# A change to a kernel

A Trainium2 kernel in Tile. Each change is traced through the code before it is run; then its result is given, and at the end why.

## The inputs

The reference program's inputs, by name, type and shape:

~~~text
L0_attn_x: float32 [16, 256, 256]
L0_attn_wq_codes: float32 [256, 2048]
L0_attn_wq_scales: float32 [8, 2048]
L0_attn_bq: float32 [2048]
L0_attn_wk_codes: float32 [256, 2048]
L0_attn_wk_scales: float32 [8, 2048]
L0_attn_bk: float32 [2048]
L0_attn_wv_codes: float32 [256, 2048]
L0_attn_wv_scales: float32 [8, 2048]
L0_attn_bv: float32 [2048]
L0_attn_wo_codes: float32 [2048, 256]
L0_attn_wo_scales: float32 [64, 256]
L0_attn_bo: float32 [256]
L0_ffn_gate_weight: float32 [64, 256]
L0_ffn_Wg: float32 [64, 176, 256]
L0_ffn_Wu: float32 [64, 176, 256]
L0_ffn_Wd: float32 [64, 256, 176]
L0_ffn_Sg: float32 [352, 256]
L0_ffn_Su: float32 [352, 256]
L0_ffn_Sd: float32 [256, 352]
~~~

## The kernel

This version passes the check below.

~~~python
import math
from contextlib import ExitStack
import concourse.bass as bass
import concourse.tile as tile
from concourse import mybir
from concourse._compat import with_exitstack
from concourse.masks import make_identity, make_upper_triangular
F32 = mybir.dt.float32
F32R = mybir.dt.float32r
I32 = mybir.dt.int32
U32 = mybir.dt.uint32
AF = mybir.ActivationFunctionType
ALU = mybir.AluOpType
AX = mybir.AxisListType
PSUM = bass.MemoryType.PSUM
P = 128
B, S, D = 16, 256, 256
NH, HD = 16, 128
FEAT = NH * HD
T = B * S
NC = T // P
DC = D // P
QB = 32
HPG = 4
NPC = NH // HPG
E, M, CAP, K = 64, 176, 96, 6
NG, TG, GS = 8, 3, 8
MH = M // 2
MS = 352
EPS = 1e-5
SC = 1.0 / math.sqrt(HD)
FLOOR = -87.3
EG = 4
CG = 4
MS_CH = [(0, 128), (128, 128), (256, 96)]
RW = D + 16
ME, MW = D + 1, D + 1 + K
EWB = 5
NY = 3
EY = 44
SG0 = NC // CG // 2
LOW = 0xFFF
BARRIER = (2, 2, 0, 1, 2, 3, 2, 1)
MANT = 0x7FFFFF
@with_exitstack
def block_kernel(ctx, tc, x, wq, sq, wk, sk, wv, sv, wo, so, bqk, bv, bo, gateT, wg, wu, wd, sgT, suT, sdT, out):
    nc = tc.nc
    x_v = x.rearrange("(c p) d -> p c d", p=P)
    out_v = out.rearrange("(c p) d -> p c d", p=P)
    dram = ctx.enter_context(tc.tile_pool(name="dram", bufs=1, space=bass.MemoryType.DRAM))
    h_d = dram.tile([T, D], F32, name="h_d")
    hT_d = dram.tile([P, NC // CG, DC, CG * P], F32, name="hT_d")
    ovT_d = dram.tile([E, T], F32, name="ovT_d")
    buf_d = dram.tile([E * CAP, RW], F32, name="buf_d")
    y_ds = [dram.tile([T, D], F32, name=f"y{i}_d") for i in range(NY)]
    keep = ctx.enter_context(tc.tile_pool(name="keep", bufs=1))
    xs = keep.tile([P, NC, D], F32, name="xs")
    lastt = keep.tile([P, E], F32, name="lastt")
    ident = keep.tile([P, P], F32, name="ident")
    eps_t = keep.tile([P, 1], F32, name="eps_t")
    nc.vector.memset(eps_t, EPS)
    make_identity(nc, ident)
    def layer_stats(pool, src, n, tag, out):
        st = pool.tile([P, n, 6], F32, tag=f"{tag}st", name=f"{tag}st")
        mv = pool.tile([P, n, 2], F32, tag=f"{tag}mv", name=f"{tag}mv")
        for c in range(n):
            nc.vector.bn_stats(st[:, c, :], src[:, c, :])
            nc.vector.bn_aggr(mv[:, c, :], st[:, c, :])
            if c == 1 and n > 2:
                yield
        sd = pool.tile([P, n], F32, tag=f"{tag}sd", name=f"{tag}sd")
        rs = pool.tile([P, n], F32, tag=f"{tag}rs", name=f"{tag}rs")
        nc.scalar.activation(sd, mv[:, :, 1], AF.Sqrt, bias=eps_t)
        nc.vector.reciprocal(rs, sd)
        out[:] = mv, rs
        yield
    def attention(split):
        wt = F32R if split else F32
        nm_ = "a" if split else "b"
        ph1, ph0 = ExitStack(), ExitStack()
        rc = ph0.enter_context(tc.tile_pool(name="rc" + nm_, bufs=1, side="right"))
        psm = ph0.enter_context(tc.tile_pool(name="psm" + nm_, bufs=2, side="right", space=PSUM, reuse_waits="tile"))
        rt = None
        wp = ph1.enter_context(tc.tile_pool(name="wp" + nm_, bufs=1))
        cp = ph1.enter_context(tc.tile_pool(name="cp" + nm_, bufs=1))
        at = ph1.enter_context(tc.tile_pool(name="at" + nm_, bufs=2))
        ps = ph1.enter_context(tc.tile_pool(name="ps" + nm_, bufs=2, space=PSUM))
        tri0 = rc.tile([P, P], F32, name="tri0")
        make_upper_triangular(nc, tri0, diag=False)
        tri = rc.tile([P, P], F32R, name="tri")
        nc.vector.tensor_copy(tri, tri0)
        ones = rc.tile([P, P], F32R, name="ones")
        nc.vector.tensor_scalar(ones, tri0, 0.0, 1.0, ALU.mult, ALU.add)
        iota = rc.tile([P, E], F32, name="iota")
        nc.gpsimd.iota(iota, [[1, E]], base=0, channel_multiplier=0, allow_small_or_imprecise_dtypes=True)
        base = rc.tile([P, E], F32, name="base")
        nc.gpsimd.iota(base, [[CAP, E]], base=1, channel_multiplier=0, allow_small_or_imprecise_dtypes=True)
        tokid = rc.tile([P, NC], F32, name="tokid")
        nc.gpsimd.iota(tokid, [[P, NC]], base=0, channel_multiplier=1, allow_small_or_imprecise_dtypes=True)
        toki = rc.tile([P, NC], I32, name="toki")
        nc.gpsimd.iota(toki, [[P, NC]], base=0, channel_multiplier=1)
        far = rc.tile([P, 1], F32, name="far")
        nc.gpsimd.iota(far, [[0, 1]], base=8192, channel_multiplier=8192, allow_small_or_imprecise_dtypes=True)
        nc.vector.memset(lastt, 0.0)
        run = rc.tile([P, E], F32, name="run")
        nc.vector.memset(run, 0.0)
        stage = ExitStack()
        wk2 = stage.enter_context(tc.tile_pool(name="wk2" + nm_, bufs=2, side="right"))
        NR = HPG * P // QB
        under = wk2.tile([NR, HPG * P], F32, tag="sb", name="under", bufs=2)
        nc.gpsimd.iota(under, [[1, HPG * P]], base=0, channel_multiplier=-QB, allow_small_or_imprecise_dtypes=True)
        sel = wk2.tile([NR, HPG, P], wt, name="sel", bufs=1)
        from0 = wk2.tile([NR, HPG * P], F32, tag="scale", name="from0", bufs=4)
        nc.vector.tensor_scalar(from0, under, 0.0, None, ALU.is_ge)
        nc.vector.scalar_tensor_tensor(
            sel.rearrange("r k p -> r (k p)"), under, float(QB), from0, ALU.is_lt, ALU.mult
        )
        zero = cp.tile([P, 256], F32, name="zero")
        empty = cp.tile([CAP, RW], F32, name="empty")
        nc.gpsimd.memset(empty[:, D:RW], 0.0)
        nc.gpsimd.iota(empty[:, D : D + 1].bitcast(I32), [[0, 1]], base=T, channel_multiplier=1)
        nc.gpsimd.memset(empty[:, ME : ME + K], -1.0)
        FW = HPG * HD
        views = {
            "wq": (wq.rearrange("(c p) f -> p c f", p=P), sq),
            "wk": (wk.rearrange("(c p) f -> p c f", p=P), sk),
            "wv": (wv.rearrange("(c p) f -> p c f", p=P), sv),
            "wo": (wo.rearrange("(h p) d -> p h d", p=P), so),
        }
        ws, fetched = {}, {}
        def piece_of(nm, j):
            codes, scales = views[nm]
            if nm == "wo":
                return codes[:, j * HPG : (j + 1) * HPG, :], scales[j * NR : (j + 1) * NR, :]
            return codes[:, :, j * FW : (j + 1) * FW], scales[:, j * FW : (j + 1) * FW]
        def fetch(nm, j):
            codes, scales = piece_of(nm, j)
            a, f = codes.shape[1] // 2, codes.shape[2]
            s = wk2.tile([NR, FW], F32, tag="scale", name=f"s{nm}{j}", bufs=4)[0 : scales.shape[0], 0:f]
            nc.sync.dma_start(s, scales)
            cs = []
            for i in range(2):
                c = wk2.tile([P, a, f], F32, tag="codes", name=f"c{nm}{j}_{i}", bufs=7)
                nc.sync.dma_start(c, codes[:, i * a : (i + 1) * a, :])
                cs.append(c.rearrange("p a f -> p (a f)"))
            fetched[nm, j] = cs, s
        def make_piece(nm, j, on_path):
            n, f = (HPG, D) if nm == "wo" else (DC, FW)
            ws[nm, j] = wp.tile([P, n, f], wt, tag=f"{nm}{j}", name=f"{nm}{j}")
            w = ws[nm, j].rearrange("p a f -> p (a f)")
            cs, s = fetched.pop((nm, j))
            r = s.shape[0]
            if split:
                sr = wk2.tile([NR, FW], F32R, tag="sr", name=f"sr{nm}{j}", bufs=1)[0:r, 0:f]
                nc.scalar.copy(sr, s)
                s = sr
            for i in range(2):
                half = slice(i * FW, (i + 1) * FW)
                pb = psm.tile([P, FW], F32, tag="misc", name=f"sp{nm}{j}_{i}")
                for k in range(n // 2):
                    nc.tensor.matmul(
                        pb[:, k * f : (k + 1) * f], lhsT=sel[0:r, i * (n // 2) + k, :], rhs=s, start=True, stop=True
                    )
                if on_path:
                    nc.vector.tensor_mul(w[:, half], cs[i], pb)
                else:
                    sb = wk2.tile([P, FW], F32, tag="sb", name=f"sb{nm}{j}_{i}", bufs=2)
                    nc.scalar.copy(sb, pb)
                    nc.gpsimd.tensor_mul(w[:, half], cs[i], sb)
        with tc.manual_schedule(engines={mybir.EngineType.SP}):
            nc.sync.dma_start(xs[:, 0:2, :], x_v[:, 0:2, :])
            first = ["wq", "wk", "wv"]
            for nm in first:
                fetch(nm, 0)
            bqk_t = cp.tile([P, NH, 2], F32, name="bqk_t")
            nc.scalar.dma_start(bqk_t, bqk)
            bv_t = cp.tile([P, NH], F32, name="bv_t")
            nc.scalar.dma_start(bv_t, bv)
            later = [(HPG * (j - 1) + i, nm, j) for j in range(1, NPC) for i, nm in enumerate(("wv", "wq", "wk"))]
            later += [(HPG * (NPC - 1) + j, "wo", j) for j in range(NPC)]
            for n, (_, nm, j) in enumerate(later):
                fetch(nm, j)
                if n == 2:
                    nc.sync.dma_start(xs[:, 2:8, :], x_v[:, 2:8, :])
            for c in range(8, NC, 8):
                nc.sync.dma_start(xs[:, c : c + 8, :], x_v[:, c : c + 8, :])
            bo_t = rc.tile([P, D], F32, name="bo_t")
            nc.sync.dma_start(bo_t, bo.partition_broadcast(P))
            gate_t = rc.tile([P, DC, E], F32, name="gate_t")
            last_in = nc.sync.dma_start(gate_t, gateT.rearrange("(c p) e -> p c e", p=P))
        if split:
            bits = cp.tile([P, FW], I32, name="bits")
            nc.vector.memset(bits, 0)
            sc_bits = cp.tile([P, 4, P], I32, name="sc_bits")
            with tc.issue_after(last_in.ins):
                for i, sv_ in enumerate((sq, sk, sv, so)):
                    nc.sync.dma_start(
                        sc_bits[:, i, :].bitcast(F32), sv_.rearrange("a b -> (a b)").rearrange("(p f) -> p f", p=P)
                    )
        def parts_of(pool, shape, tag, name, bufs):
            if not split:
                return [pool.tile(shape, F32, tag=tag, name=name, bufs=bufs)]
            return [pool.tile(shape, F32R, tag=f"{tag}{i}", name=f"{name}_{i}", bufs=bufs) for i in range(2)]
        def clear_slots():
            with tc.issue_after(marks[-1].ins):
                nc.vector.memset(empty[:, 0:D], 0.0)
            nc.sync.dma_start(buf_d.rearrange("(e c) d -> c e d", c=CAP), empty.unsqueeze(1).to_broadcast([CAP, E, RW]))
        def clear_sums(i):
            with tc.issue_after(marks[-1].ins):
                nc.vector.memset(zero, 0.0)
            r0 = 0 if i else SG0 * CG * P
            n = (T - r0) // P
            nc.sync.dma_start(
                y_ds[i][r0:T].rearrange("(p r) d -> p r d", p=P), zero.unsqueeze(1).to_broadcast([P, n, D])
            )
        in_mv = cp.tile([P, NC, 2], F32, name="in_mv")
        in_rs = cp.tile([P, NC], F32, name="in_rs")
        in_done = [0]
        def in_stats(c0, n, finish=True):
            for c in range(c0, c0 + n):
                st = at.tile([P, 6], F32, tag="inst", name=f"inst{c}")
                nc.vector.bn_stats(st, xs[:, c, :])
                nc.vector.bn_aggr(in_mv[:, c, :], st)
            if finish:
                done = slice(in_done[0], c0 + n)
                in_done[0] = c0 + n
                nc.scalar.activation(in_rs[:, done], in_mv[:, done, 1], AF.Sqrt, bias=eps_t)
                nc.vector.reciprocal(in_rs[:, done], in_rs[:, done])
        xnT = {}
        def norm_in(b):
            xn = at.tile([P, 2, D], F32, tag="xn", name=f"xn{b}")
            for c in range(2):
                n = 2 * b + c
                nc.vector.tensor_scalar(
                    xn[:, c, :], xs[:, n, :], in_mv[:, n, 0:1], in_rs[:, n : n + 1], ALU.subtract, ALU.mult
                )
            pt = psm.tile([P, DC, S], F32, tag="misc", name=f"xnp{b}")
            for dc in range(DC):
                for c in range(2):
                    nc.tensor.transpose(pt[:, dc, c * P : (c + 1) * P], xn[:, c, dc * P : (dc + 1) * P], ident)
            xnT[b] = parts_of(at, [P, DC, S], "xnT", f"xnT{b}", 2)
            nc.scalar.copy(xnT[b][0], pt)
            if split:
                nc.vector.tensor_tensor(xnT[b][1], pt, xnT[b][0].bitcast(F32), ALU.subtract)
        vs = {}
        def project_v(b, j, c):
            if c == 0:
                vs[b, j] = at.tile([P, 2, FW], F32, tag="v", name=f"v{b}_{j}", bufs=2)
            pv = psm.tile([P, FW], F32, tag="misc", name=f"pv{b}_{j}_{c}")
            terms = [(x, dc) for dc in range(DC) for x in xnT[b]]
            for i, (x, dc) in enumerate(terms):
                nc.tensor.matmul(
                    pv, lhsT=x[:, dc, c * P : (c + 1) * P], rhs=ws["wv", j][:, dc, :],
                    start=i == 0, stop=i == len(terms) - 1,
                )
            nc.scalar.copy(vs[b, j][:, c, :], pv)
        qks, pexp, pT, oT = {}, {}, {}, {}
        marks = []
        def project_qk(b, h):
            j, o = h // HPG, (h % HPG) * HD
            pq = ps.tile([P, 2, S], F32, tag="qk", name=f"pq{b}_{h}")
            for m, w in enumerate((ws["wq", j], ws["wk", j])):
                terms = [(x, dc) for dc in range(DC) for x in xnT[b]]
                for i, (x, dc) in enumerate(terms):
                    nc.tensor.matmul(
                        pq[:, m, :], lhsT=w[:, dc, o : o + HD], rhs=x[:, dc, :],
                        start=i == 0, stop=i == len(terms) - 1,
                    )
            qk = at.tile([P, 2, S], F32, tag="qk", name=f"qk{b}_{h}", bufs=3)
            marks[0:] = [nc.vector.tensor_tensor(qk, pq, bqk_t[:, h, :].unsqueeze(2).to_broadcast([P, 2, S]), ALU.add)]
            qks[b, h] = qk
        def scores(b, h):
            qk = qks.pop((b, h))
            sc = ps.tile([P, 2, S], F32, tag="sc", name=f"sc{b}_{h}")
            for c in range(2):
                nc.tensor.matmul(sc[:, c, :], lhsT=qk[:, 0, c * P : (c + 1) * P], rhs=qk[:, 1, :], start=True, stop=True)
            nm = at.tile([P, 2], F32, tag="nm", name=f"nm{b}_{h}")
            nc.vector.tensor_reduce(nm, sc, AX.X, ALU.max, negate=True)
            nms = at.tile([P, 2], F32, tag="nms", name=f"nms{b}_{h}")
            nc.vector.tensor_scalar_mul(nms, nm, SC)
            pe = at.tile([P, 2, S], F32, tag="pe", name=f"pe{b}_{h}", bufs=3)
            ssum = at.tile([P, 2], F32, tag="ssum", name=f"ssum{b}_{h}")
            for c in range(2):
                nc.scalar.activation(
                    pe[:, c, :], sc[:, c, :], AF.Exp, bias=nms[:, c : c + 1], scale=SC, accum_out=ssum[:, c : c + 1]
                )
            rs = at.tile([P, 2], F32, tag="rsum", name=f"rsum{b}_{h}")
            nc.vector.reciprocal(rs, ssum)
            for c in range(2):
                nc.vector.tensor_scalar_mul(pe[:, c, :], pe[:, c, :], rs[:, c : c + 1])
            pexp[b, h] = pe
        def turn(b, h):
            pe = pexp.pop((b, h))
            pt = ps.tile([P, 2, S], F32, tag="pt", name=f"pt{b}_{h}", bufs=1)
            for kc in range(2):
                for c in range(2):
                    nc.tensor.transpose(pt[:, kc, c * P : (c + 1) * P], pe[:, c, kc * P : (kc + 1) * P], ident)
            pT[b, h] = at.tile([P, 2, S], F32, tag="pT", name=f"pT{b}_{h}")
            nc.scalar.copy(pT[b, h], pt)
        def weigh(b, h):
            if h == 0:
                oT[b] = parts_of(at, [P, NH, S], "oT", f"oT{b}", 1)
            t = pT.pop((b, h))
            v, o = vs[b, h // HPG], (h % HPG) * HD
            po = ps.tile([P, S], F32, tag="o", name=f"po{b}_{h}", bufs=1)
            for kc in range(2):
                nc.tensor.matmul(po, lhsT=v[:, kc, o : o + HD], rhs=t[:, kc, :], start=kc == 0, stop=kc == 1)
            nc.vector.tensor_scalar_add(oT[b][0][:, h, :], po, bv_t[:, h : h + 1])
            if split:
                nc.vector.scalar_tensor_tensor(
                    oT[b][1][:, h, :], po, bv_t[:, h : h + 1], oT[b][0][:, h, :].bitcast(F32), ALU.add, ALU.subtract
                )
        att = {}
        def project_out(b):
            g = b // 2
            if b % 2 == 0:
                att[g] = rt.tile([P, CG, D], F32, tag="att", name=f"att{g}", bufs=1)
            o = oT.pop(b)
            for c in range(2):
                pp = psm.tile([P, D], F32, tag="misc", name=f"pp{b}_{c}")
                terms = [(x, h) for h in range(NH) for x in o]
                for i, (x, h) in enumerate(terms):
                    nc.tensor.matmul(
                        pp, lhsT=x[:, h, c * P : (c + 1) * P], rhs=ws["wo", h // HPG][:, h % HPG, :],
                        start=i == 0, stop=i == len(terms) - 1,
                    )
                nc.vector.tensor_tensor(att[g][:, (b % 2) * 2 + c, :], pp, bo_t, ALU.add)
        def last_tokens():
            pl = psm.tile([E, P], F32, tag="misc", name="lastp")
            nc.tensor.transpose(pl, lastt, ident)
            lf = rt.tile([E, 1], F32, name="lf")
            nc.vector.tensor_reduce(lf, pl, AX.X, ALU.max)
            li = rt.tile([E, 1], I32, name="li")
            nc.vector.tensor_copy(li, lf)
            hl = rt.tile([E, D], F32, name="hl")
            nc.gpsimd.indirect_dma_start(
                out=hl, out_offset=None, in_=h_d[:, :],
                in_offset=bass.IndirectOffsetOnAxis(ap=li[:, 0:1], axis=0),
                bounds_check=T - 1, oob_is_err=False,
            )
            hls.append(hl)
        hls = []
        def put_last():
            ins = nc.gpsimd.dma_start(buf_d.rearrange("(e c) d -> e c d", c=CAP)[:, CAP - 1, 0:D], hls[0])
            tc.declare_no_dep(ins.ins, group="scatter" + nm_, reason="the scatters fill no last slot")
            tc.add_to_no_dep_group("scatter" + nm_, ins.ins)
        def route(c0, n):
            g, c1 = c0 // CG, c0 % CG
            final = c0 + n == NC
            mid = c0 + n <= NC - CG
            fine = c0 + n <= NC - 2 * CG
            def halves():
                for c in range(0, n, 2):
                    yield range(c, c + 2)
            def tile_of(*shape, dt=F32, tag, bufs=1):
                t = rt.tile([P, CG * shape[0], *shape[1:]], dt, tag=tag, name=f"{tag}{c0}", bufs=bufs)
                return t[:, 0 : n * shape[0]]
            a = att[g][:, c1 : c1 + n, :]
            out = []
            for _ in layer_stats(rt, a, n, "n2", out):
                if mid:
                    yield
            mv, rs = out
            for cs in halves():
                for c in cs:
                    nc.vector.tensor_scalar(
                        a[:, c, :], a[:, c, :], mv[:, c, 0:1], rs[:, c : c + 1], ALU.subtract, ALU.mult
                    )
                if fine:
                    yield
            x1 = xs[:, c0 : c0 + n, :]
            nc.vector.tensor_add(x1, x1, a)
            yield
            h = tile_of(1, RW, tag="h", bufs=2)
            out = []
            for _ in layer_stats(rt, x1, n, "n3", out):
                if mid:
                    yield
            mv, rs = out
            for cs in halves():
                for c in cs:
                    nc.vector.tensor_scalar(
                        h[:, c, 0:D], x1[:, c, :], mv[:, c, 0:1], rs[:, c : c + 1], ALU.subtract, ALU.mult
                    )
                if fine and cs[0] == 0:
                    yield
            nc.gpsimd.dma_start(h_d.rearrange("(c p) d -> p c d", p=P)[:, c0 : c0 + n, :], h[:, :, 0:D])
            nc.vector.tensor_copy(h[:, :, D].bitcast(I32), toki[:, c0 : c0 + n])
            nc.vector.memset(h[:, :, MW + K : RW], 0.0)
            yield
            hT = rt.tile([P, DC, CG * P], F32, tag="hT", name=f"hT{c0}")[:, :, 0 : n * P]
            for dc in range(DC):
                pt = psm.tile([P, n * P], F32, tag="misc", name=f"hp{c0}_{dc}")
                for c in range(n):
                    nc.tensor.transpose(pt[:, c * P : (c + 1) * P], h[:, c, dc * P : (dc + 1) * P], ident)
                nc.scalar.copy(hT[:, dc, :], pt)
            nc.scalar.dma_start(hT_d[:, g, :, c1 * P : (c1 + n) * P], hT)
            yield
            pl = psm.tile([P, n, E], F32, tag="misc", name=f"pl{c0}")
            for c in range(n):
                for dc in range(DC):
                    nc.tensor.matmul(
                        pl[:, c, :], lhsT=hT[:, dc, c * P : (c + 1) * P], rhs=gate_t[:, dc, :],
                        start=dc == 0, stop=dc == DC - 1,
                    )
            mx = tile_of(1, tag="mx")
            nc.vector.tensor_reduce(mx, pl, AX.X, ALU.max)
            z = tile_of(1, E, tag="z")
            nc.vector.tensor_tensor(z, pl, mx.unsqueeze(2).to_broadcast([P, n, E]), ALU.subtract)
            ez = tile_of(1, E, tag="ez")
            nc.scalar.activation(ez, z, AF.Exp)
            yield
            gm = tile_of(1, NG, tag="gm")
            nc.vector.tensor_reduce(gm, z.rearrange("p c (g s) -> p c g s", s=GS), AX.X, ALU.max)
            gv = tile_of(1, 8, tag="gv")
            gi = tile_of(1, 8, dt=U32, tag="gi")
            for cs in halves():
                for c in cs:
                    nc.vector.max(gv[:, c, :], gm[:, c, :])
                    nc.vector.max_index(gi[:, c, :], gv[:, c, :], gm[:, c, :])
                if fine:
                    yield
            gf = tile_of(1, TG, tag="gf")
            nc.vector.tensor_copy(gf, gi[:, :, 0:TG])
            go = tile_of(1, TG, NG, tag="go")
            nc.vector.tensor_tensor(
                go, iota[:, 0:NG].unsqueeze(1).unsqueeze(1).to_broadcast([P, n, TG, NG]),
                gf.unsqueeze(3).to_broadcast([P, n, TG, NG]), ALU.is_equal,
            )
            gk = tile_of(1, NG, tag="gk")
            nc.vector.tensor_reduce(gk, go.rearrange("p c k g -> p c g k"), AX.X, ALU.add)
            gb = tile_of(1, NG, tag="gb")
            nc.vector.tensor_scalar(gb, gk, -FLOOR, FLOOR, ALU.mult, ALU.add)
            if fine:
                yield
            key = tile_of(1, E, tag="key")
            key4 = key.rearrange("p c (g s) -> p (c g) s", s=GS)
            nc.vector.scalar_tensor_tensor(
                key4, z.rearrange("p c (g s) -> p (c g) s", s=GS), FLOOR,
                gk.rearrange("p c g -> p (c g)").unsqueeze(2).to_broadcast([P, n * NG, GS]), ALU.max, ALU.mult,
            )
            nc.vector.tensor_tensor(
                key4, key4, gb.rearrange("p c g -> p (c g)").unsqueeze(2).to_broadcast([P, n * NG, GS]), ALU.add
            )
            yield
            kv = tile_of(1, 8, tag="kv")
            ki = tile_of(1, 8, dt=U32, tag="ki")
            for cs in halves():
                for c in cs:
                    nc.vector.max(kv[:, c, :], key[:, c, :])
                    nc.vector.max_index(ki[:, c, :], kv[:, c, :], key[:, c, :])
                if fine:
                    yield
            k2 = tile_of(2, tag="k2")
            nc.vector.tensor_copy(k2.rearrange("p (c k) -> p c k", k=2), ki[:, :, K:8])
            oh = tile_of(2, E, tag="oh")
            nc.vector.tensor_tensor(
                oh, iota.unsqueeze(1).to_broadcast([P, n * 2, E]), k2.unsqueeze(2).to_broadcast([P, n * 2, E]), ALU.is_equal
            )
            oh4 = oh.rearrange("p (c k) e -> p c k e", k=2)
            if fine:
                yield
            for c in range(n):
                nc.vector.match_replace(key[:, c, :], kv[:, c, :], key[:, c, :], 1.0)
            if fine:
                yield
            mk = tile_of(1, E, dt=F32R, tag="mk")
            mkf = mk.bitcast(F32)
            nc.vector.scalar_tensor_tensor(mk, key, 0.5, oh4[:, :, 0, :], ALU.is_ge, ALU.subtract)
            nc.vector.tensor_tensor(mk, mkf, oh4[:, :, 1, :], ALU.subtract)
            if not final:
                yield
            runs = rt.tile([P, CG + 1, E], F32R, tag="runs", name=f"runs{c0}")
            nc.vector.tensor_copy(runs[:, 0, :], run)
            for c in range(n):
                nc.vector.tensor_add(runs[:, c + 1, :], runs[:, c, :].bitcast(F32), mkf[:, c, :])
                nc.vector.scalar_tensor_tensor(
                    lastt, mkf[:, c, :], tokid[:, c0 + c : c0 + c + 1], lastt, ALU.mult, ALU.max
                )
                if fine and c == 1:
                    yield
            nc.vector.tensor_copy(run, runs[:, n, :].bitcast(F32))
            pp = psm.tile([P, n, E], F32, tag="misc", name=f"pos{c0}")
            nc.tensor.matmul(pp, lhsT=ones, rhs=runs[:, 0:n, :], start=True, stop=False)
            nc.tensor.matmul(pp, lhsT=tri, rhs=mk, start=False, stop=True)
            pos = tile_of(1, E, tag="key")
            nc.scalar.copy(pos, pp)
            if final:
                last_tokens()
            ek = tile_of(1, 8, tag="ek")
            nc.scalar.activation(ek, kv, AF.Exp)
            zs = tile_of(1, tag="zs")
            nc.vector.tensor_reduce(zs, ez, AX.X, ALU.add)
            zr = tile_of(1, tag="zr")
            nc.vector.reciprocal(zr, zs)
            nc.vector.tensor_tensor(
                h[:, :, MW : MW + K], ek[:, :, 0:K], zr.unsqueeze(2).to_broadcast([P, n, K]), ALU.mult
            )
            nc.vector.tensor_copy(h[:, :, ME : ME + K], ki[:, :, 0:K])
            yield
            low = tile_of(1, E, tag="low")
            nc.vector.scalar_tensor_tensor(low, pos, float(CAP - 1), mkf, ALU.is_lt, ALU.mult)
            num = tile_of(1, E, tag="z")
            nc.vector.tensor_tensor(num, pos, base.unsqueeze(1).to_broadcast([P, n, E]), ALU.add)
            nc.vector.tensor_tensor(num, num, low, ALU.mult)
            if fine:
                yield
            sv = tile_of(1, 8, tag="sv")
            for c in range(n):
                nc.vector.max(sv[:, c, :], num[:, c, :])
            ov = tile_of(1, 8, tag="ov")
            nc.vector.tensor_scalar(ov, sv, 0.0, far, ALU.is_equal, ALU.mult)
            si = tile_of(1, 8, dt=I32, tag="si", bufs=2)
            nc.vector.scalar_tensor_tensor(si, ov, -1.0, sv, ALU.add, ALU.add)
            for c in range(n):
                for k in range(K):
                    ins = nc.gpsimd.indirect_dma_start(
                        out=buf_d[:, :],
                        out_offset=bass.IndirectOffsetOnAxis(ap=si[:, c, k : k + 1], axis=0),
                        in_=h[:, c, :], in_offset=None,
                        bounds_check=E * CAP - 1, oob_is_err=False,
                    )
                    tc.declare_no_dep(ins.ins, group="scatter" + nm_, reason="no two write one row within the bound")
                    tc.add_to_no_dep_group("scatter" + nm_, ins.ins)
            if final:
                put_last()
            yield
            wov = tile_of(1, E, tag="z")
            nc.vector.tensor_tensor(wov, mkf, low, ALU.subtract)
            nc.vector.tensor_tensor(ez, ez, zr.unsqueeze(2).to_broadcast([P, n, E]), ALU.mult)
            nc.vector.tensor_tensor(wov, wov, ez, ALU.mult)
            pt = psm.tile([E, n * P], F32, tag="misc", name=f"wovp{c0}")
            for c in range(n):
                nc.tensor.transpose(pt[:, c * P : (c + 1) * P], wov[:, c, :], ident)
            yield
            ovT = rt.tile([P, DC, CG * P], F32, tag="hT", name=f"ovT{c0}")[0:E, 0, 0 : n * P]
            nc.scalar.copy(ovT, pt)
            nc.scalar.dma_start(ovT_d[:, c0 * P : (c0 + n) * P], ovT)
        def check_codes(n):
            todo = [(nm, j, i) for nm in views for j in range(NPC) for i in range(2)]
            if chks:
                with tc.issue_after(marks[-1].ins):
                    nc.vector.tensor_tensor(bits, bits, chks.pop(), ALU.bitwise_or)
            if n < len(todo):
                nm, j, i = todo[n]
                codes = piece_of(nm, j)[0]
                a = codes.shape[1] // 2
                t = rt.tile([P, a, codes.shape[2]], F32, tag="chk", name=f"chk{nm}{j}_{i}")
                nc.sync.dma_start(t, codes[:, i * a : (i + 1) * a, :])
                chks.append(t.rearrange("p a f -> p (a f)").bitcast(I32))
        chks = []
        def find_bits():
            nc.vector.tensor_scalar(bits, bits, LOW, None, ALU.bitwise_and)
            nc.vector.tensor_scalar(sc_bits, sc_bits, MANT, None, ALU.bitwise_and)
            f2 = cp.tile([P, 2], F32, name="f2")
            nc.vector.tensor_reduce(f2[:, 0:1], bits, AX.X, ALU.max)
            nc.vector.tensor_reduce(f2[:, 1:2], sc_bits.rearrange("p a b -> p (a b)"), AX.X, ALU.max)
            f1 = cp.tile([P, 1], F32, name="f1")
            nc.vector.tensor_reduce(f1, f2, AX.X, ALU.max)
            pf = psm.tile([1, P], F32, tag="misc", name="pf")
            nc.tensor.transpose(pf, f1, ident)
            ff = cp.tile([1, 1], F32, name="ff")
            nc.vector.tensor_reduce(ff, pf, AX.X, ALU.max)
            flag = keep.tile([1, 1], I32, name="flag")
            nc.vector.tensor_scalar_min(flag, ff, 1.0)
            return flag
        flag = None
        in_stats(0, 2)
        norm_in(0)
        for nm in first:
            make_piece(nm, 0, True)
        for c in range(2):
            project_v(0, 0, c)
        steps = [(b, h) for b in range(B) for h in range(NH)]
        n = len(steps)
        routing = []
        for i in range(n + 4):
            if i < n:
                b, h = steps[i]
                if later and later[0][0] == i:
                    make_piece(*later.pop(0)[1:], False)
                    if not later:
                        stage.close()
                        rt = ph0.enter_context(
                            tc.tile_pool(name="rt" + nm_, bufs=1, side="right", reuse_waits="tile")
                        )
                if 2 <= i < 8 or 18 <= i < 10 + NC:
                    with tc.issue_after(marks[0].ins):
                        in_stats(i if i < 8 else i - 10, 1, i in (7, 9 + NC))
                if i == 20:
                    clear_slots()
                if i in (28, 40, 60):
                    clear_sums((28, 40, 60).index(i))
                if h == 10 and b + 1 < B:
                    norm_in(b + 1)
                project_qk(b, h)
            if 1 <= i <= n:
                scores(*steps[i - 1])
            if i < n and i % 2 == 0 and i + HPG < n:
                bb, hh = steps[i + HPG]
                project_v(bb, hh // HPG, (i % HPG) // 2)
            if 2 <= i <= n + 1:
                turn(*steps[i - 2])
            if i >= 4 and i % NH == 3:
                bb = i // NH - 1
                project_out(bb)
                if bb == B - 2:
                    routing.append(route(2 * bb, 2))
                elif bb % 2 == 1 and bb < B - 1:
                    routing.append(route(2 * bb - 2, CG))
            if 3 <= i <= n + 2:
                weigh(*steps[i - 3])
            if routing and next(routing[0], 0) == 0:
                routing.pop(0)
            if split and i >= 88 and i % 4 == 0:
                check_codes((i - 88) // 4)
            if split and i == 232:
                with tc.issue_after(marks[0].ins):
                    flag = find_bits()
        for r in routing:
            for _ in r:
                pass
        ph1.close()
        return flag, route(NC - 2, 2), ph0
    def ffn(nm_, last_route, ph0):
        EN = mybir.EngineType
        ph2, ph3, ph4 = ExitStack(), ExitStack(), ExitStack()
        cp = ph2.enter_context(tc.tile_pool(name="cp2" + nm_, bufs=1, reuse_waits="tile"))
        ep = ph2.enter_context(tc.tile_pool(name="ep" + nm_, bufs=2, reuse_waits="tile"))
        ewp = ph3.enter_context(tc.tile_pool(name="ewp" + nm_, bufs=EWB, reuse_waits="tile"))
        ps = ph2.enter_context(tc.tile_pool(name="ps2" + nm_, bufs=2, space=PSUM, reuse_waits="tile"))
        eids = cp.tile([CAP, E], F32, name="eids")
        nc.gpsimd.iota(eids, [[1, E]], base=0, channel_multiplier=0, allow_small_or_imprecise_dtypes=True)
        last = cp.tile([CAP, 1], F32, name="last")
        nc.gpsimd.iota(last, [[0, 1]], base=0, channel_multiplier=1, allow_small_or_imprecise_dtypes=True)
        nc.vector.tensor_scalar(last, last, float(CAP - 1), None, ALU.is_equal)
        ol = cp.tile([E, D], F32, name="ol")
        sg_t = cp.tile([P, DC, MS], F32, name="sg_t")
        nc.sync.dma_start(sg_t, sgT.rearrange("(c p) m -> p c m", p=P))
        su_t = cp.tile([P, DC, MS], F32, name="su_t")
        nc.sync.dma_start(su_t, suT.rearrange("(c p) m -> p c m", p=P))
        sd_t = cp.tile([P, len(MS_CH), D], F32, name="sd_t")
        for i, (m0, m) in enumerate(MS_CH):
            nc.sync.dma_start(sd_t[0:m, i, :], sdT[m0 : m0 + m, :])
        hTs, aTs, gus = {}, {}, {}
        def load_h(g):
            hTs[g] = ep.tile([P, DC, CG * P], F32, tag="hT", name=f"hs{g}")
            nc.scalar.dma_start(hTs[g], hT_d[:, g])
        def shared_in(g, i, ws=(0, 1)):
            m0, m = MS_CH[i]
            for w in ws:
                w = (sg_t, su_t)[w]
                pg = ps.tile([P, CG * P], F32, tag="a", name=f"sp{g}_{i}", bufs=4)
                for dc in range(DC):
                    nc.tensor.matmul(
                        pg[0:m, :], lhsT=w[:, dc, m0 : m0 + m], rhs=hTs[g][:, dc, :], start=dc == 0, stop=dc == DC - 1
                    )
                gus.setdefault((g, i), []).append(pg)
        def shared_act(g, i):
            m = MS_CH[i][1]
            if i == 0:
                aTs[g] = ep.tile([P, len(MS_CH), CG * P], F32, tag="aT", name=f"aT{g}")
            pg, pu = gus.pop((g, i))
            sg = ep.tile([P, CG * P], F32, tag="ssg", name=f"ssg{g}_{i}")
            nc.scalar.activation(sg[0:m, :], pg[0:m, :], AF.Silu)
            nc.vector.tensor_mul(aTs[g][0:m, i, :], sg[0:m, :], pu[0:m, :])
        def shared_out(po, g, c, start, stop):
            for i, (m0, m) in enumerate(MS_CH):
                nc.tensor.matmul(
                    po, lhsT=aTs[g][0:m, i, c * P : (c + 1) * P], rhs=sd_t[0:m, i, :],
                    start=start and i == 0, stop=stop and i == len(MS_CH) - 1,
                )
        ss = {}
        def shared_put(g, c):
            if c == 0:
                ss[g] = ep.tile([P, CG, D], F32, tag="ssg2", name=f"s{g}", bufs=1)
            s = ss[g]
            po = ps.tile([P, 2, D], F32, tag="o", name=f"so{g}_{c}")
            for i in range(2):
                shared_out(po[:, i, :], g, c + i, True, True)
            nc.scalar.copy(s[:, c : c + 2, :], po)
            if c and g < SG0:
                nc.scalar.dma_start(y_ds[0][g * CG * P : (g + 1) * CG * P].rearrange("(c p) d -> p c d", p=P), s)
        NG_ = E // EG
        wts, bns, bTs, wcs, toks, prods, acts, obs = {}, {}, {}, {}, {}, {}, {}, {}
        def group_tile(name):
            return ewp.tile([P, EG * (2 * DC * M + 2 * D)], F32, tag="w", name=name)
        def load_group(g, js=None):
            if g not in wts:
                t = group_tile(f"w{g}")
                n = EG * DC * M
                wts[g] = [t[:, i * n : (i + 1) * n].rearrange("p (e c m) -> p e c m", e=EG, c=DC) for i in range(2)]
                wts[g].append(t[0:MH, 2 * n :].rearrange("p (e c d) -> p e c d", e=EG, c=2))
            j0, j1 = (0, EG) if js is None else (js, js + 1)
            for a, b in zip(wts[g], (wg, wu, wd)):
                nc.sync.dma_start(a[:, j0:j1], b[:, g * EG + j0 : g * EG + j1])
        def shared_steps():
            late = []
            for g in range(SG0):
                for i in range(len(MS_CH)):
                    shared_in(g, i, (0,))
                    yield
                    shared_in(g, i, (1,))
                    for f in late:
                        f()
                    late = [lambda g=g, i=i: shared_act(g, i)]
                    if i == 0 and 1 <= g < SG0 - 1:
                        load_h(g + 1)
                    yield
                    if i == 1 and g >= 1:
                        for c in range(0, CG, 2):
                            shared_put(g - 1, c)
                            yield
            shared_act(SG0 - 1, len(MS_CH) - 1)
            yield
            for c in range(0, CG, 2):
                shared_put(SG0 - 1, c)
        with tc.manual_schedule(engines={EN.PE, EN.DVE, EN.Activation, EN.SP}):
            load_h(0)
            load_h(1)
            for g in range(EWB):
                load_group(g)
            sh = shared_steps()
            for fill in BARRIER:
                for _ in range(fill):
                    next(sh)
                next(last_route, None)
            for _ in last_route:
                next(sh, None)
            for _ in sh:
                pass
        ph0.close()
        xp = ph4.enter_context(tc.tile_pool(name="xp" + nm_, bufs=2, side="right", reuse_waits="tile"))
        pst = ph4.enter_context(tc.tile_pool(name="pst" + nm_, bufs=2, side="right", space=PSUM, reuse_waits="tile"))
        def load_buf(g, j=None):
            if g not in bns:
                bns[g] = xp.tile([CAP, EG, RW], F32, tag="bn", name=f"bn{g}", bufs=5)
            rows = buf_d.rearrange("(g j c) d -> g c j d", j=EG, c=CAP)[g]
            if j is None:
                nc.gpsimd.dma_start(bns[g], rows)
            else:
                nc.sync.dma_start(bns[g][:, j], rows[:, j])
        def slot_weights(g):
            bn = bns[g]
            eq = xp.tile([CAP, EG, K], F32, tag="eq", name=f"eq{g}")
            nc.vector.tensor_tensor(
                eq, bn[:, :, ME : ME + K],
                eids[:, g * EG : (g + 1) * EG].unsqueeze(2).to_broadcast([CAP, EG, K]), ALU.is_equal,
            )
            nc.vector.tensor_tensor(eq, eq, bn[:, :, MW : MW + K], ALU.mult)
            wcs[g] = xp.tile([CAP, EG], F32, tag="wc", name=f"wc{g}")
            nc.vector.tensor_reduce(wcs[g], eq, AX.X, ALU.add)
            nc.vector.tensor_scalar_add(wcs[g], wcs[g], last[:, 0:1])
            toks[g] = xp.tile([CAP, EG], I32, tag="tok", name=f"tok{g}", bufs=5)
            nc.vector.tensor_copy(toks[g], bn[:, :, D].bitcast(I32))
        def rows_turn(e):
            bn, j = bns[e // EG], e % EG
            pt = pst.tile([P, DC, CAP], F32, tag="t", name=f"bp{e}")
            for dc in range(DC):
                nc.tensor.transpose(pt[:, dc, :], bn[:, j, dc * P : (dc + 1) * P], ident[0:CAP, 0:CAP])
            bTs[e] = xp.tile([P, DC, CAP], F32, tag="bT", name=f"bT{e}", bufs=3)
            nc.vector.tensor_copy(bTs[e], pt)
        def expert_in(e):
            g, j = e // EG, e % EG
            bT = bTs.pop(e)
            pg = ps.tile([CAP, 2, M], F32, tag="a", name=f"pg{e}", bufs=4)
            for m in range(2):
                for dc in range(DC):
                    nc.tensor.matmul(
                        pg[:, m, :], lhsT=bT[:, dc, :], rhs=wts[g][m][:, j, dc, :], start=dc == 0, stop=dc == DC - 1
                    )
            sg = xp.tile([CAP, M], F32, tag="sg", name=f"sg{e}")
            nc.scalar.activation(sg, pg[:, 0, :], AF.Silu)
            return sg, pg
        def expert_mul(e, sg, pg):
            prods[e] = xp.tile([CAP, M], F32, tag="prod", name=f"prod{e}")
            nc.vector.tensor_mul(prods[e], sg, pg[:, 1, :])
        def expert_turn(e):
            a = prods.pop(e)
            pt = pst.tile([MH, 2, CAP], F32, tag="t", name=f"ap{e}")
            for mc in range(2):
                nc.tensor.transpose(pt[:, mc, :], a[:, mc * MH : (mc + 1) * MH], ident[0:CAP, 0:CAP])
            acts[e] = xp.tile([MH, 2, CAP], F32, tag="act", name=f"act{e}")
            nc.vector.tensor_copy(acts[e], pt)
        def expert_out(e):
            g, j = e // EG, e % EG
            if j == 0:
                obs[g] = xp.tile([CAP, EG, D], F32, tag="ob", name=f"ob{g}", bufs=3)
            a = acts.pop(e)
            po = ps.tile([CAP, D], F32, tag="o", name=f"eo{e}")
            for mc in range(2):
                nc.tensor.matmul(po, lhsT=a[:, mc, :], rhs=wts[g][2][:, j, mc, :], start=mc == 0, stop=mc == 1)
            nc.scalar.mul(obs[g][:, j, :], po, wcs[g][:, j : j + 1])
            nc.gpsimd.indirect_dma_start(
                out=y_ds[e % (NY if e < EY else 2)][:, :],
                out_offset=bass.IndirectOffsetOnAxis(ap=toks[g][:, j : j + 1], axis=0),
                in_=obs[g][:, j, :], in_offset=None,
                bounds_check=T - 1, oob_is_err=False, compute_op=ALU.add,
            )
            if j == EG - 1:
                nc.scalar.dma_start(ol[g * EG : (g + 1) * EG, :], obs[g][CAP - 1 : CAP, :, :])
        G = SG0 + 1
        ends = [0, G, 1, 2, G + 1, 3, SG0, G + 2]
        pieces = {0: (G + 1, 1), 1: (G + 1, 2), 2: (G + 2, 0), 4: (G + 2, 1), 5: (G + 2, 2)}
        ys, ovTs, stat = {}, {}, {}
        Y, V = CG * D, CG * P
        def place(t, at, g, i):
            ys.setdefault(g, {})[i] = t[:, at : at + Y].rearrange("p (c d) -> p c d", d=D)
        def load_sum(g, i):
            nc.sync.dma_start(ys[g][i], y_ds[i][g * V : (g + 1) * V].rearrange("(c p) d -> p c d", p=P))
        def load_ov(t, at, g):
            ovTs[g] = t[0:E, at : at + V]
            nc.sync.dma_start(ovTs[g], ovT_d[:, g * V : (g + 1) * V])
        def load_early(k):
            if k < EWB:
                t = group_tile(f"y{k}")
                if k < 2:
                    for n in range(4):
                        place(t, n * Y, ends[4 * k + n], 2)
                        load_sum(ends[4 * k + n], 2)
                else:
                    for n in range(4):
                        place(t, n * Y, ends[2 * (k - 2) + n // 2], n % 2)
                load_ov(t, 4 * Y, ends[k])
                return
            for n in range(5):
                t = xp.tile([P, EG * RW], F32, tag="bn", name=f"yr{n}", bufs=5)
                if n == 0:
                    load_ov(t, 0, ends[5])
                    load_ov(t, V, ends[6])
                else:
                    place(t, 0, ends[6 + (n - 1) // 2], (n - 1) % 2)
            t = xp.tile([P, Y], F32, tag="ob", name="yo", bufs=3)
            load_ov(t, 0, ends[7])
        with tc.manual_schedule():
            for g in range(EWB):
                load_buf(g)
            rows_turn(0)
            rows_turn(1)
            slot_weights(0)
            load_h(SG0)
            load_h(G)
            for e in range(E + 2):
                g, j = e // EG, e % EG
                if e + 2 < E:
                    rows_turn(e + 2)
                if e < E:
                    sg, pg = expert_in(e)
                if e in (24, 32, 40):
                    shared_in(SG0, (e - 24) // 8)
                if 1 <= e <= E:
                    expert_turn(e - 1)
                if e < E:
                    expert_mul(e, sg, pg)
                if e in (25, 33, 41):
                    shared_act(SG0, (e - 25) // 8)
                    if e == 41:
                        load_h(G + 1)
                if e in (46, 54):
                    shared_put(SG0, (e - 46) // 4)
                if j == 2 and g + 1 < NG_:
                    slot_weights(g + 1)
                if e >= 2:
                    expert_out(e - 2)
                if e >= E:
                    shared_in(G, 0, (e - E,))
                g, j = divmod(e - 1, EG)
                if g >= 1:
                    if g + EWB - 1 < NG_:
                        load_buf(g + EWB - 1, j)
                        load_group(g + EWB - 1, j)
                    elif j == 0:
                        load_early(g + EWB - 1 - NG_)
            ph5 = ExitStack()
            yp = ph5.enter_context(tc.tile_pool(name="yp" + nm_, bufs=2, reuse_waits="tile"))
            def put_out(g, c):
                y = ys[g][2][:, c : c + 2, :]
                po = ps.tile([P, 2, D], F32, tag="o", name=f"ov{g}_{c}")
                for i in range(2):
                    if g > SG0:
                        shared_out(po[:, i, :], g, c + i, True, False)
                    nc.tensor.matmul(
                        po[:, i, :], lhsT=ovTs[g][:, (c + i) * P : (c + i + 1) * P], rhs=ol, start=g <= SG0, stop=True
                    )
                return lambda: nc.vector.tensor_tensor(y, y, po, ALU.add)
            def sum_two(g):
                nc.gpsimd.tensor_add(ys[g][0], ys[g][0], ys[g][1])
            def take_stats(g, c, n):
                y = ys[g][0][:, c : c + n, :]
                nc.vector.tensor_add(y, y, ys[g][2][:, c : c + n, :])
                st = yp.tile([P, n, 6], F32, tag=f"st{n}", name=f"st{g}_{c}")
                mv = yp.tile([P, n, 2], F32, tag=f"mv{n}", name=f"mv{g}_{c}")
                for i in range(n):
                    nc.vector.bn_stats(st[:, i, :], y[:, i, :])
                    nc.vector.bn_aggr(mv[:, i, :], st[:, i, :])
                rs = yp.tile([P, n], F32, tag=f"rs{n}", name=f"rs{g}_{c}")
                nc.scalar.activation(rs, mv[:, :, 1], AF.Sqrt, bias=eps_t)
                stat[g, c] = rs, mv
            def norm_out(g, c, n, eng):
                y = ys[g][0][:, c : c + n, :]
                rs, mv = stat.pop((g, c))
                nc.vector.reciprocal(rs, rs)
                nb = yp.tile([P, n], F32, tag=f"nb{n}", name=f"nb{g}_{c}")
                nc.vector.scalar_tensor_tensor(nb, mv[:, :, 0], -1.0, rs, ALU.mult, ALU.mult)
                for i in range(n):
                    nc.scalar.activation(y[:, i, :], y[:, i, :], AF.Identity, bias=nb[:, i : i + 1], scale=rs[:, i : i + 1])
                return lambda: (
                    eng.tensor_add(y, y, xs[:, g * CG + c : g * CG + c + n, :]),
                    nc.sync.dma_start(out_v[:, g * CG + c : g * CG + c + n, :], y),
                )
            load_early(EWB)
            nc.gpsimd.tensor_add(ys[SG0][2], ys[SG0][2], ss[SG0])
            for g in ends:
                for i in range(2):
                    load_sum(g, i)
            shared_in(G, 1)
            shared_act(G, 0)
            shared_in(G, 2)
            shared_act(G, 1)
            load_h(G + 2)
            shared_in(G + 1, 0)
            shared_act(G, 2)
            sum_two(ends[0])
            act = lambda: shared_act(G + 1, 0)
            for n, g in enumerate(ends):
                if n + 1 < len(ends):
                    add = [put_out(g, 0), put_out(g, 2)]
                    if act:
                        act()
                        act = None
                    if n in pieces:
                        shared_in(*pieces[n])
                        act = lambda u=pieces[n]: shared_act(*u)
                    for f in add:
                        f()
                    take_stats(g, 0, CG)
                    f = norm_out(g, 0, CG, nc.gpsimd)
                    sum_two(ends[n + 1])
                    f()
                    continue
                for c in (0, 2):
                    put_out(g, c)()
                    take_stats(g, c, 2)
                    norm_out(g, c, 2, nc.gpsimd if c == 0 else nc.vector)()
            ph5.close()
            ph4.close()
            ph3.close()
            ph2.close()
    flag, r, ph0 = attention(True)
    ffn("a", r, ph0)
    more = nc.values_load(flag[0:1, 0:1], min_val=0, max_val=1)
    with tc.If(more != 0):
        _, r, ph0 = attention(False)
        ffn("b", r, ph0)
def kernel(**inputs):
    import numpy as np
    import concourse.bacc as bacc
    from concourse.bass_utils import run_bass_kernel_spmd
    a = {k: np.asarray(v) for k, v in inputs.items()}
    A, F = "L0_attn_", "L0_ffn_"
    def experts_in(w):
        return w.reshape(E, M, DC, P).transpose(3, 0, 2, 1)
    arrays = {
        "x": a[A + "x"].reshape(T, D),
        "wq": a[A + "wq_codes"], "sq": a[A + "wq_scales"],
        "wk": a[A + "wk_codes"], "sk": a[A + "wk_scales"],
        "wv": a[A + "wv_codes"], "sv": a[A + "wv_scales"],
        "wo": a[A + "wo_codes"], "so": a[A + "wo_scales"],
        "bqk": np.stack([a[A + "bq"].reshape(NH, HD).T, a[A + "bk"].reshape(NH, HD).T], axis=2),
        "bv": a[A + "bv"].reshape(NH, HD).T,
        "bo": a[A + "bo"],
        "gateT": a[F + "gate_weight"].T,
        "wg": experts_in(a[F + "Wg"]),
        "wu": experts_in(a[F + "Wu"]),
        "wd": a[F + "Wd"].reshape(E, D, 2, MH).transpose(3, 0, 2, 1),
        "sgT": a[F + "Sg"].T, "suT": a[F + "Su"].T, "sdT": a[F + "Sd"].T,
    }
    arrays = {k: np.ascontiguousarray(v) for k, v in arrays.items()}
    nc = bacc.Bacc("TRN2", target_bir_lowering=False, num_devices=1)
    args = [
        nc.dram_tensor(k, v.shape, mybir.dt.from_np(v.dtype), kind="ExternalInput").ap() for k, v in arrays.items()
    ]
    args.append(nc.dram_tensor("out", (T, D), F32, kind="ExternalOutput").ap())
    with tile.TileContext(nc) as tc:
        block_kernel(tc, *args)
    r = run_bass_kernel_spmd(nc, [arrays], core_ids=[0])
    return r.results[0]["out"].reshape(B, S, D)
~~~

## The check

Each version is built for the chip and then run in the instruction-level simulator with its race detector on. The run must end, and the outputs must be finite and agree with the reference within bounds. A version can fail by a data race, a semaphore race, a deadlock, NaN or inf, wrong values, a read of memory that it has not written, or a refusal by the build. The simulator fills memory that was never written with NaN and refuses most reads of bytes that still belong to an earlier tile. Tile gives a tile its slot at its first write; tiles of one tag take their slots in the order in which the code first writes them, while other ready work may be reordered; a deadlock over slots is found when the kernel is built.

## Change 1, to the kernel above

~~~diff
--- before.py
+++ after.py
@@ -893,9 +893,11 @@
                 for i in range(n):
                     nc.vector.bn_stats(st[:, i, :], y[:, i, :])
                     nc.vector.bn_aggr(mv[:, i, :], st[:, i, :])
+                stat[g, c] = mv
+            def take_root(g, c, n):
                 rs = yp.tile([P, n], F32, tag=f"rs{n}", name=f"rs{g}_{c}")
-                nc.scalar.activation(rs, mv[:, :, 1], AF.Sqrt, bias=eps_t)
-                stat[g, c] = rs, mv
+                nc.scalar.activation(rs, stat[g, c][:, :, 1], AF.Sqrt, bias=eps_t)
+                stat[g, c] = rs, stat[g, c]
             def norm_out(g, c, n, eng):
                 y = ys[g][0][:, c : c + n, :]
                 rs, mv = stat.pop((g, c))
@@ -904,10 +906,8 @@
                 nc.vector.scalar_tensor_tensor(nb, mv[:, :, 0], -1.0, rs, ALU.mult, ALU.mult)
                 for i in range(n):
                     nc.scalar.activation(y[:, i, :], y[:, i, :], AF.Identity, bias=nb[:, i : i + 1], scale=rs[:, i : i + 1])
-                return lambda: (
-                    eng.tensor_add(y, y, xs[:, g * CG + c : g * CG + c + n, :]),
-                    nc.sync.dma_start(out_v[:, g * CG + c : g * CG + c + n, :], y),
-                )
+                eng.tensor_add(y, y, xs[:, g * CG + c : g * CG + c + n, :])
+                nc.sync.dma_start(out_v[:, g * CG + c : g * CG + c + n, :], y)
             load_early(EWB)
             nc.gpsimd.tensor_add(ys[SG0][2], ys[SG0][2], ss[SG0])
             for g in ends:
@@ -921,27 +921,31 @@
             shared_in(G + 1, 0)
             shared_act(G, 2)
             sum_two(ends[0])
-            act = lambda: shared_act(G + 1, 0)
+            act, norm = (G + 1, 0), None
             for n, g in enumerate(ends):
-                if n + 1 < len(ends):
-                    add = [put_out(g, 0), put_out(g, 2)]
-                    if act:
-                        act()
-                        act = None
-                    if n in pieces:
-                        shared_in(*pieces[n])
-                        act = lambda u=pieces[n]: shared_act(*u)
-                    for f in add:
-                        f()
-                    take_stats(g, 0, CG)
-                    f = norm_out(g, 0, CG, nc.gpsimd)
+                tail = n + 1 == len(ends)
+                add = [put_out(g, 0), put_out(g, 2)]
+                if n in pieces:
+                    shared_in(*pieces[n])
+                if not tail:
                     sum_two(ends[n + 1])
+                if norm is not None:
+                    norm_out(norm, 0, CG, nc.gpsimd)
+                if tail:
+                    break
+                for f in add:
                     f()
-                    continue
-                for c in (0, 2):
-                    put_out(g, c)()
-                    take_stats(g, c, 2)
-                    norm_out(g, c, 2, nc.gpsimd if c == 0 else nc.vector)()
+                take_stats(g, 0, CG)
+                if act:
+                    shared_act(*act)
+                act, norm = pieces.get(n), g
+                take_root(g, 0, CG)
+            for f, c in zip(add, (0, 2)):
+                f()
+                take_stats(g, c, 2)
+                take_root(g, c, 2)
+            norm_out(g, 0, 2, nc.gpsimd)
+            norm_out(g, 2, 2, nc.vector)
             ph5.close()
             ph4.close()
             ph3.close()
~~~

### Trace

1. The diff, hunk by hunk.
   - Hunk 1: `take_stats` stores only `mv` in `stat[g, c]`. A new `take_root` allocates `rs` (tag `rs{n}`, pool `yp`, bufs 2), runs the Sqrt ACTIVATE and stores the pair.
   - Hunk 2: `norm_out` no longer returns a lambda. It issues the residual add and the store to `out_v` itself.
   - Hunk 3: the tail loop. `act` becomes a tuple and `norm` carries the previous group. `norm_out` of group n-1 runs in trip n, `sum_two` comes earlier, and `shared_act` comes after `take_stats`. The last group gets both `put_out` calls up front. Touched: PSUM tags `o` (bufs 2) and `a` (bufs 4), SBUF tags `aT`, `ssg`, `st4/mv4/rs4/nb4`, `st2/mv2/rs2/nb2`, and the `ys` regions.

2. Constants. NC = 4096/128 = 32 and CG = 4, so SG0 = 32//4//2 = 4 and G = 5. `ends` = [0, 5, 1, 2, 6, 3, 4, 7]. `pieces` = {0: (6,1), 1: (6,2), 2: (7,0), 4: (7,1), 5: (7,2)}.

3. The value in `stat`. `stat[g, c] = rs, stat[g, c]` evaluates its right side first, giving `(rs, mv)`, and `rs, mv = stat.pop((g, c))` unpacks in that order. Each `norm_out` comes after both calls for its key: in trip n for group n-1, and after the closing zip for keys (7,0) and (7,2). Sqrt reads `stat[g, c][:, :, 1]`, which is the `mv` that `bn_aggr` has just written. This closes.

4. Could a group be skipped or normalized twice? `norm` starts as None and is set to `g` at the end of trips 0 to 6. The first value is group 0, which is falsy, but the test is `if norm is not None`. Trip 1 normalizes 0, trip 2 normalizes 5, trip 4 normalizes 2, and trip 7 normalizes 4 before `if tail: break`. After the break `g` is 7, and its two halves follow. All eight are covered exactly once.

5. `act` by hand.
   - Before the loop `act` is (6,0).
   - Trip 0: `shared_in(6,1)`, then `shared_act(6,0)`, then `act` = (6,1).
   - Trip 1: in (6,2), act (6,1).
   - Trip 2: in (7,0), act (6,2).
   - Trip 3: no piece, act (7,0), then `pieces.get(3)` is None.
   - Trip 4: in (7,1), no act.
   - Trip 5: in (7,2), act (7,1).
   - Trip 6: act (7,2), then None.

   Every `gus` entry is popped once, after both its tiles exist. `aTs[7]` is created at i == 0 in trip 3, before i = 1 and 2 use it.

6. Is `aTs` complete when `put_out` reads it? `put_out(5)` runs in trip 1, and act (5,2) precedes the loop. `put_out(6)` runs in trip 4, and act (6,2) is in trip 2. `put_out(7)` runs in trip 7, and act (7,2) is in trip 6. Tag `aT` has two slots: aT6 follows aT4, whose last read is `shared_put` at e = 54. aT7 follows aT5, whose last read is `put_out(5)` in trip 1, while aT7 is first written in trip 3. No read of unwritten bytes arises.

7. PSUM tag `a`, four slots. On entry to trip 0 the only tiles without a consumer issued are the two of (6,0), because `shared_act(G, 2)` has been issued. `shared_in(6,1)` makes four. In trip 1 `shared_in(6,2)` needs the slots of (6,0), whose consumers were issued at the end of trip 0. In trip 2 (7,0) takes the slots of (6,1), consumed at the end of trip 1. The original issued an act before the next `shared_in`, and here it comes after. Does that make five or six live? At trip 0 it is exactly 4, and every later trip starts with 2 and goes to 4. Closed by the count.

8. PSUM tag `o`, two slots. Both tiles of a trip are written at its top and read by `for f in add: f()`, before the next trip's `put_out`. In trip 7 the tiles are read in the zip, where nothing else allocates `o`. Each tile is 2*256*4 = 2048 bytes, one bank. The i = 1 group starts after the i = 0 group has stopped, so the `first_mm` clear described in the Trainium skill's PSUM page breaks no open sum. The VectorE read of the tile depends on the last matmul, and the slot rule keeps the next PE write behind that read.

9. Can the manual order deadlock? `with tc.manual_schedule():` keeps each engine in code order, so a cycle needs a wait on something written later in the code.
   - PE in trip n: `put_out` waits on adds of n-1; `shared_in` waits on acts of earlier trips.
   - DVE in trip n: reciprocal and `nb` of n-1, adds, stats, then the `shared_act` multiply.
   - ACT in trip n: Identity of n-1, Silu, Sqrt.
   - Pool in trip n: `sum_two` of n+1, then the residual add of n-1.

   The reciprocal waits on Sqrt of n-1, which is earlier in the code. The Identity waits on `nb`, just issued. The multiply waits on Silu, just before it. All waits point backwards.

10. `yp` slots. `mv4` of trip n-1 is last read by `norm_out` in trip n, before `take_stats` of n, so one `mv4` is live at a time, and likewise `rs4`. At the end, tags `mv2`, `rs2` and `nb2` each hold two tiles, c = 0 and c = 2, with bufs 2. `st2` also has two. No third tile of any tag is written ahead of a release. Tags and shapes are the same as before, so no space grows.

11. `sum_two` moved earlier: does it touch what `norm_out` or stats use? In trip n it writes `ys[ends[n+1]][0]`. `norm_out` works on `ys[ends[n-1]][0]`, stats on `ys[ends[n]][0]`: three distinct groups. Its inputs were loaded by `for g in ends: for i in range(2): load_sum(g, i)` before the loop. For trip 7, `sum_two(7)` ran in trip 6. Groups that share a physical tile lie at separate offsets n*Y, so the byte ranges are disjoint.

12. The stored value. `take_stats` adds `ys[g][2]`, which the lambda updated, into `ys[g][0]` first. In the final zip f for c = 0 covers chunks 0:2 and f for c = 2 covers 2:4, matching `take_stats(g, c, 2)`. The in-place Identity on ACT follows the stats reads through a tile dependency. `eng.tensor_add` follows Identity, and the SP store follows the add. `nc.sync.dma_start` has no later load in this phase to hold up.

13. Operand legality. Sqrt reads SBUF `mv` and `eps_t`. Pool adds read only SBUF, as the Trainium skill's GPSIMD page demands. The PSUM adds stay on `nc.vector` with a single PSUM input. DVE adds with two SBUF inputs start at partition 0. Nothing new is illegal.

14. Weighing. Arithmetic is unchanged; only the order moves. The riskiest access is `shared_in(6,1)` in trip 0, issued before `shared_act(6,0)`. It fits because `shared_act(G, 2)` before the loop leaves two of four `a` slots to reuse. The next is the late read of `mv` and `rs` in `norm_out`, closed by one live tile per trip against two slots. No failure was found, so a pass is forecast.

Verdict before the run: it passes the check (chance of passing: 95 in 100).

### Result

The version passed the check. It also gave the right result on a Trainium2 chip.

## Why change 1 passed

A near version produced NaN or inf:

~~~text
output 0 (16, 256, 256): relative error nan (under 2e-2 is asked for); farthest at (0, 0, 0): nan for -2.5050711631774902; 131072 of 1048576 elements are not finite
~~~

From that version to this one:

~~~diff
--- before.py
+++ after.py
@@ -930,5 +930,5 @@
                 if not tail:
                     sum_two(ends[n + 1])
-                if norm:
+                if norm is not None:
                     norm_out(norm, 0, CG, nc.gpsimd)
                 if tail:
~~~

The easiest place to break is the carried `norm`. `ends` is [0, 5, 1, 2, 6, 3, 4, 7], so the first group carried is 0, which Python treats as false. `if norm is not None:` lets trip 1 call `norm_out(0, 0, CG, nc.gpsimd)`, the only code that normalizes group 0 and stores its rows to `out_v`. That Python rule, together with the code's list, decides the case.

The near version had `if norm:`. Trip 1 then skipped group 0 alone; 5, 1, 2, 6, 3 and 4 are true, and 7 is handled after the loop. Group 0 is CG * P = 512 tokens of D = 256, or 131072 elements, exactly the count in the message, and its farthest point (0, 0, 0) lies in those rows. The simulator's NaN fill of unwritten memory explains the values.

Elsewhere the reordering holds: trip 0 fills all four `a` slots with groups (6,0) and (6,1), and `shared_act(*act)` frees the first pair before trip 1's `shared_in`. For every group but the last, Sqrt is issued a trip before the reciprocal that reads it; for group 7 both come after the loop, Sqrt first. The version also gave the right result on a chip.

The trace in hindsight. The forecast was right. Step 4 decided it: it named group 0 as falsy and quoted the test that admits it, which the near version's 131072 non-finite elements confirm.

Step 7 is false in "every later trip starts with 2 and goes to 4". Trips 3 and 6 start with 2 and add none, and trip 4 starts with 0 and reaches 2; trip 7 has none. The maximum is still 4, so its conclusion stands.

The run settles the doubts over `a` slots and manual order in steps 7 and 9. No step rested on left-out lines.

To carry over. When a loop carries a group index into its next trip to delay work, check that the first-trip test compares with `None`, because index 0 is false, and list which groups reach the store.
